# A change to a kernel

A Trainium2 kernel in raw Bass. Each change is traced through the code before it is run; then its result is given, and at the end why.

## The inputs

The reference program's inputs, by name, type and shape:

~~~text
L0_attn_a_x: float32 [2, 1024, 128]
L0_attn_a_wq: float32 [128, 1024]
L0_attn_a_wk: float32 [128, 256]
L0_attn_a_wv: float32 [128, 256]
L0_attn_a_wo: float32 [1024, 128]
L0_attn_b_W_qkv: float32 [128, 3072]
L0_attn_b_W_out: float32 [1024, 128]
L0_ffn_wqkv: float32 [2, 128, 1536]
L0_ffn_q_scale: float32 [2, 64]
L0_ffn_k_scale: float32 [2, 64]
L0_ffn_wo: float32 [2, 512, 128]
L0_ffn_ln_g: float32 [2, 128]
L0_ffn_ln_b: float32 [2, 128]
L0_ffn_w1: float32 [2, 128, 682]
L0_ffn_b1: float32 [2, 682]
L0_ffn_w2: float32 [2, 341, 128]
L0_ffn_b2: float32 [2, 128]
L1_attn_a_w_qkv: float32 [128, 384]
L1_attn_a_b_qkv: float32 [384]
L1_attn_a_w_proj: float32 [128, 128]
L1_attn_a_b_proj: float32 [128]
L1_attn_b_ln1_g: float32 [128]
L1_attn_b_ln1_b: float32 [128]
L1_attn_b_Wqkv: float32 [128, 384]
L1_attn_b_bqkv: float32 [384]
L1_attn_b_Wo: float32 [128, 128]
L1_attn_b_bo: float32 [128]
L1_attn_b_ln2_g: float32 [128]
L1_attn_b_ln2_b: float32 [128]
L1_attn_b_W1: float32 [128, 512]
L1_attn_b_b1: float32 [512]
L1_attn_b_W2: float32 [512, 128]
L1_attn_b_b2: float32 [128]
L1_ffn_gate_w: bfloat16 [32, 128]
L1_ffn_bias: float32 [32]
L1_ffn_W1: bfloat16 [32, 128, 64]
L1_ffn_W3: bfloat16 [32, 128, 64]
L1_ffn_W2: bfloat16 [32, 64, 128]
L1_ffn_sw1: bfloat16 [64, 128]
L1_ffn_sw3: bfloat16 [64, 128]
L1_ffn_sw2: bfloat16 [128, 64]
L2_attn_a_Wq: float32 [128, 128]
L2_attn_a_bq: float32 [128]
L2_attn_a_Wk: float32 [128, 128]
L2_attn_a_bk: float32 [128]
L2_attn_a_Wv: float32 [128, 128]
L2_attn_a_bv: float32 [128]
L2_attn_b_Wq: float32 [128, 128]
L2_attn_b_bq: float32 [128]
L2_attn_b_Wk: float32 [128, 128]
L2_attn_b_bk: float32 [128]
L2_attn_b_Wv: float32 [128, 128]
L2_attn_b_bv: float32 [128]
L2_attn_b_Wo: float32 [128, 128]
L2_attn_b_bo: float32 [128]
L2_ffn_W1: float32 [512, 128]
L2_ffn_b1: float32 [512]
L2_ffn_W2: float32 [128, 512]
L2_ffn_b2: float32 [128]
L2_ffn_scale: float32 []
L3_attn_a_k: float32 [1, 512, 128]
L3_attn_a_v: float32 [1, 512, 128]
L3_attn_a_scale_factor: float32 [1]
L3_attn_a_dropout_p: float32 [1]
L3_attn_b_W_dq: float32 [64, 128]
L3_attn_b_W_uq: float32 [128, 64]
L3_attn_b_W_dkv: float32 [64, 128]
L3_attn_b_W_uk: float32 [128, 64]
L3_attn_b_W_uv: float32 [128, 64]
L3_attn_b_W_o: float32 [128, 128]
L3_ffn_q_node_w: float32 [15, 128]
L3_ffn_q_node_b: float32 [15]
L3_ffn_q_w1: float32 [16, 128, 64]
L3_ffn_q_b1: float32 [16, 64]
L3_ffn_q_w2: float32 [16, 64, 128]
L3_ffn_q_b2: float32 [16, 128]
L3_ffn_k_node_w: float32 [15, 128]
L3_ffn_k_node_b: float32 [15]
L3_ffn_k_w1: float32 [16, 128, 64]
L3_ffn_k_b1: float32 [16, 64]
L3_ffn_k_w2: float32 [16, 64, 128]
L3_ffn_k_b2: float32 [16, 128]
L3_ffn_v_node_w: float32 [15, 128]
L3_ffn_v_node_b: float32 [15]
L3_ffn_v_w1: float32 [16, 128, 64]
L3_ffn_v_b1: float32 [16, 64]
L3_ffn_v_w2: float32 [16, 64, 128]
L3_ffn_v_b2: float32 [16, 128]
~~~

## The kernel

This version passes the check below. Parts that the changes do not touch are left out, as marked.

~~~python
from contextlib import ExitStack, contextmanager
import numpy as np
import concourse.bass as bass
from concourse import mybir
F32 = mybir.dt.float32
BF16 = mybir.dt.bfloat16
ALU = mybir.AluOpType
ACT = mybir.ActivationFunctionType
AX_X = mybir.AxisListType.X
P = 128
S = 1024
NT = S // P
HALF = 512
NH = S // HALF
# ... lines 15 to 18 left out
QPH = HALF // P
# ... lines 20 to 33 left out
        self.QS, self.KS = sb("q_pieces", [P, 4, S], BF16), sb("k_pieces", [P, 4, S], BF16)
        self.T1, self.T2 = sb("turned", [P, S]), sb("squares", [P, S])
# ... lines 36 to 38 left out
        self.coef64 = sb("piece_coefs64", [P, 3])
# ... lines 40 to 49 left out
        self.rest = self.HT[:, 0:2, :]
# ... lines 51 to 81 left out
        self.before = sb("before", [P, P])
# ... lines 83 to 85 left out
        self.first = sb("first_rows", [P, 3, P], BF16)
# ... lines 87 to 89 left out
        self.PS = ctx.enter_context(nc.psum_tensor("psum", [P, 8, HALF], F32))
    def banks(self, first, n=2):
# ... lines 92 to 117 left out
        def _(sp):
            for dst, src in todo:
                sp.dma_start(dst[:], src).then_inc(loaded, 16)
            sp.dma_start(c.H[:, 0:6, :], d["c_masks"]).then_inc(loaded, 16)
            sp.dma_start(c.Y[:, 0:3, :], d["c_first"]).then_inc(loaded, 16)
            sp.dma_start(c.onehot[96:100, :], d["c_ident"][0:4, 0:4]).then_inc(loaded, 16)
        @block.vector
        def _(dve):
            dve.memset(c.ones[:, :], 1.0).then_inc(const_set, 1)
            dve.memset(c.negmax_row[:, :, :], 0.0).then_inc(const_set, 1)
            dve.memset(c.carry[0][:, :], 0.0).then_inc(const_set, 1)
            dve.memset(c.carry[1][:, :], 0.0).then_inc(const_set, 1)
            dve.wait_ge(loaded, 16 * (len(todo) + 3))
            dve.tensor_copy(c.identb[:, :], c.ident[:, :]).then_inc(const_set, 1)
            dve.tensor_copy(c.masks[:, :, :], c.H[:, 0:6, :]).then_inc(const_set, 1)
            dve.tensor_copy(c.first[:, :, :], c.Y[:, 0:3, :]).then_inc(const_set, 1)
# ... lines 134 to 136 left out
        def _(sp):
            sp.dma_start(c.X[:, :, :], one(c.dram["x"], b).rearrange("(t p) d -> p t d", p=P)).then_inc(loaded, 16)
            sp.wait_ge(loaded, 16)
# ... lines 140 to 142 left out
        def _(sp):
            sp.dma_start(one(c.dram["out"], b).rearrange("(t p) d -> p t d", p=P), c.X[:, :, :]).then_inc(stored, 16)
            sp.wait_ge(stored, 16)
# ... lines 146 to 148 left out
        def _(dve):
            dve.tensor_tensor(target[:, :, :], target[:, :, :], part, ALU.add).then_inc(added, 1)
# ... lines 151 to 153 left out
        def _(dve):
            dve.tensor_copy(c.H[:, :, 0:64], src[:, :, 0:64]).then_inc(done, 1)
            dve.memset(c.H[0:1, 0:1, 64:P], 0.0).then_inc(done, 1)
        @block.sync
        def _(sp):
            sp.dma_start(c.H[1:P, :, 64:P], src[0:P - 1, :, 64:P]).then_inc(moved, 16)
            sp.dma_start(c.H[0:1, 1:NT, 64:P], src[P - 1:P, 0:NT - 1, 64:P]).then_inc(moved, 16)
            sp.wait_ge(moved, 32)
def norm_and_turn(c, src, norm=None, gains=None, shift=False):
    with c.stage("ln_loaded", "ln_stats_done", "ln_aggr_done", "ln_root", "ln_rstd_done",
# ... lines 164 to 169 left out
            def _(sp):
                sp.dma_start(c.gcols[:, 0:2], gains).then_inc(loaded, 16)
# ... lines 172 to 188 left out
        def _(pe):
            for t in range(NT):
                if norm is not None:
                    pe.wait_ge(normed, t + 1)
                pe.transpose(tiles[:, t, :], src_t[:, t, :], c.ident[:, :]).then_inc(turned, 1)
        @block.scalar
        def _(act):
# ... lines 196 to 206 left out
            for h in range(NH):
                act.wait_ge(turned, (h + 1) * (NT // NH))
                part = c.XT[:, h * HALF:(h + 1) * HALF]
# ... lines 210 to 232 left out
        def _(dve):
            dve.memset(c.VA[:, :, :], 1.0).then_inc(ones_set, 1)
def project(c, w, heads, bias=None, rope=None, xpos=None):
    turned = rope is not None or xpos is not None
    slots = 5 if turned else 3
    with c.stage("w_loaded", "projected", "rope_one", "rope_two", "rope_sum", "squared", "norm_summed",
# ... lines 239 to 251 left out
        def _(sp):
            sp.dma_start(c.W[:, 0:slots, :], w).then_inc(loaded, 16)
            if bias is not None:
                cols, row = bias
                sp.dma_start(c.bcols[:, 0:slots - 1], cols).then_inc(b_loaded, 16)
                sp.dma_start(c.vbias[:, :], row.partition_broadcast(P)).then_inc(b_loaded, 16)
# ... lines 258 to 350 left out
def attend(c, heads, out_at):
    units = [(h, half) for h in range(heads.n) for half in range(NH)]
    QPH = HALF // P
    pitch = P // heads.n
    work = []
    for u, (h, half) in enumerate(units):
        for k in range(heads.key_tiles):
            cols = [q - half * QPH for q in range(half * QPH, (half + 1) * QPH)
# ... lines 359 to 361 left out
    first = [min(i for i, x in enumerate(work) if x[0] == u) for u in range(len(units))] + [len(work)]
    RING = QPH + 1
    first_index = {32: 0, 64: 1, 128: 2}[pitch]
    with c.stage("rows_ready", "rows_read", "scores_ready", "probs_ready", "pv_done",
# ... lines 366 to 373 left out
        def _(pe):
# ... lines 375 to 421 left out
            def weighted(n):
# ... lines 423 to 427 left out
                for j in range(lo, hi):
                    bank, col = o_at(j)
# ... lines 430 to 451 left out
        def _(act):
            for n, (u, k, lo, hi) in enumerate(work):
                act.wait_ge(scores_ready, n + 1)
                if n >= 3:
                    act.wait_ge(pv_done, n - 2)
                act.activation(c.probs[:, n % 3, lo * P:hi * P], c.PS[:, 4 + n % 2, lo * P:hi * P], ACT.Exp,
                               scale=heads.scale).then_inc(probs_ready, 1)
        @block.vector
        def _(dve):
# ... lines 461 to 474 left out
            def divide(u):
# ... lines 476 to 484 left out
                if d < P:
                    dve.reciprocal(c.rden[:, :, :], o[:, :, d:d + 1]).then_inc(rden_done, 1)
                    dve.wait_ge(rden_done, u + 1)
                    dve.tensor_tensor(out_at(h, half), o[:, :, 0:d], c.rden[:, :, :].to_broadcast([P, QPH, d]),
                                      ALU.mult).then_inc(out_done, 1)
# ... lines 490 to 502 left out
def project_out(c, target, w, bias=None):
    with c.stage("wo_loaded", "ctx_turned", "ctx_out", "y_ready", "y_added") as \
            (block, loaded, turned, ctx_out, y_ready, y_added):
        @block.sync
        def _(sp):
            sp.dma_start(c.WO[:, :], w).then_inc(loaded, 16)
            if bias is not None:
                sp.dma_start(c.vbias[:, :], bias.partition_broadcast(P)).then_inc(loaded, 16)
        @block.tensor
        def _(pe):
            for t in range(NT):
                pe.transpose(c.tiles(0)[:, t, :], c.CTX[:, t, :], c.ident[:, :]).then_inc(turned, 1)
            pe.wait_ge(loaded, 32 if bias is not None else 16)
            for t in range(NT):
                if t % (NT // NH) == 0:
                    pe.wait_ge(ctx_out, t // (NT // NH) + 1)
                pe.matmul(c.tiles(2)[:, t, :], c.CT[:, t * P:(t + 1) * P], c.WO[:, :],
                          start=True, stop=True).then_inc(y_ready, 1)
        @block.scalar
        def _(act):
            for h in range(NH):
                act.wait_ge(turned, (h + 1) * (NT // NH))
                act.activation(c.CT[:, h * HALF:(h + 1) * HALF], c.PS[:, h, :], ACT.Copy).then_inc(ctx_out, 1)
        @block.vector
        def _(dve):
            if bias is not None:
                dve.wait_ge(loaded, 32)
                dve.tensor_tensor(target[:, :, :], target[:, :, :], c.vbias[:, None, :].to_broadcast([P, NT, P]),
                                  ALU.add).then_inc(y_added, 1)
                dve.wait_ge(y_added, 1)
            for h in range(NH):
                dve.wait_ge(y_ready, (h + 1) * (NT // NH))
                t = slice(h * (NT // NH), (h + 1) * (NT // NH))
                dve.tensor_tensor(target[:, t, :], target[:, t, :], c.tiles(2)[:, t, :], ALU.add).then_inc(y_added, 1)
def head_norms(c, w, scales):
    n_heads = w.shape[-1] // 64
    with c.stage("w_loaded", "scales_loaded", "natural_ready", "square_done", "square_summed", "norm_root", "norm_clip", "norm_inv") as \
# ... lines 540 to 544 left out
        def _(sp):
            sp.dma_start(w_sb, w).then_inc(loaded, 16)
            sp.dma_start(c.gcols[:, :], scales).then_inc(scales_loaded, 16)
            sp.wait_ge(scales_loaded, 16)
        @block.tensor
        def _(pe):
            pe.wait_ge(loaded, 16)
            for t in range(NT):
                if t >= 4:
                    pe.wait_ge(squared, t - 3)
                for h in range(NH):
                    mm = pe.matmul(c.PS[:, 2 * (t % 4) + h, :], c.XT[:, t * P:(t + 1) * P],
                                   w_sb[:, h * HALF:(h + 1) * HALF], start=True, stop=True)
                mm.then_inc(natural, 1)
        @block.scalar
        def _(act):
            for t in range(NT):
                act.wait_ge(natural, t + 1)
                if t >= 2:
                    act.wait_ge(summed, t - 1)
                act.activation(squares[t % 2], c.banks(2 * (t % 4)), ACT.Square).then_inc(squared, 1)
            act.wait_ge(summed, NT)
            act.activation(norms, norms, ACT.Sqrt).then_inc(root, 1)
        @block.vector
        def _(dve):
            for t in range(NT):
                dve.wait_ge(squared, t + 1)
                dve.tensor_reduce(c.gates[:, t, 0:n_heads], squares[t % 2].rearrange("p (h d) -> p h d", d=64),
                                  AX_X, ALU.add).then_inc(summed, 1)
            dve.wait_ge(root, 1)
            dve.tensor_scalar(norms, norms, 1e-12, None, ALU.max).then_inc(clipped, 1)
            dve.wait_ge(clipped, 1)
            dve.reciprocal(norms, norms).then_inc(inverted, 1)
    turn_gates(c, n_heads, tokens=False)
class PairPrep:
    SEMS = ("w_loaded", "projected", "turn_one", "turn_two", "turn_done", "turn_sum", "top_done", "rest_done",
            "piece2_done", "pieces_done", "v_ready", "v_out", "sel_cast", "norm_rows")
    PARTS = 8
    def __init__(self, c, w, sets, rope, xpos, sel, sems, alone=False):
        self.c, self.w, self.sets, self.rope, self.xpos, self.sel = c, w, sets, rope, xpos, sel
        self.alone = alone
        (self.w_loaded, self.projected, self.turn_one, self.turn_two, self.turn_done, self.turn_sum, self.top_done,
         self.rest_done, self.piece2_done, self.pieces_done, self.v_ready, self.v_out, self.sel_cast,
         self.norm_rows) = sems
        self.turned = rope is not None or xpos is not None
        self.per_item = 2 if self.turned else 1
        self.slots = 4 * self.per_item + 1
        self.sel_rows = None if sel is None else sel.shape[1]
        self.loads = 1 if sel is None else 2
        self.xs = (c.QT[:, 0:HALF], c.QT[:, HALF:S], c.KT[:, 0:HALF])
        self.tops = (c.QB[:, 0:HALF], c.QB[:, HALF:S])
        self.steps = [("part", t) for t in range(self.PARTS)]
        self.steps += [("flush", self.PARTS), ("values", 0), ("flush", self.PARTS + 1), ("values", 1)]
    def item(self, T):
        n = T % self.PARTS // 2
        return n, n // 2, n % 2, slice(T % 2 * HALF, (T % 2 + 1) * HALF)
    def bank(self, T):
        return (2 + 2 * (T % 2 if self.alone else 0)) if self.turned else 2 + T % 2
    def load(self, sp, pair):
        c = self.c
        sp.dma_start(c.W[:, 0:self.slots, :], one(self.w, pair)).then_inc(self.w_loaded, 16)
        if self.sel is not None:
            sp.dma_start(c.SEL[0:self.sel_rows, :, :], one(self.sel, pair)).then_inc(self.w_loaded, 16)
    def tensor(self, pe, s, kind, t, loaded):
        c, T = self.c, self.PARTS * s + t
        if kind == "part":
            n, h, side, cols = self.item(T)
            if t == 0:
                if loaded:
                    pe.wait_ge(self.w_loaded, 16 * loaded)
                if s:
                    pe.wait_ge(self.v_out, 2 * s)
            elif self.turned and not (self.alone and t == 1):
# ... lines 618 to 620 left out
            if not self.turned and t >= 2:
                pe.wait_ge(self.rest_done, T - 1)
            for x in range(self.per_item):
                mm = pe.matmul(c.PS[:, self.bank(T) + x, :], c.W[:, self.per_item * n + x, :], c.XT[:, cols],
                               start=True, stop=True)
            mm.then_inc(self.projected, 1)
            if self.xpos is not None:
                pe.wait_ge(self.sel_cast, s + 1)
                if T:
                    pe.wait_ge(self.turn_sum, T)
                pe.matmul(c.PS[:, 1, :], c.selb[0:self.sel_rows, n, :], c.gatesT[0:self.sel_rows, cols],
                          start=True, stop=True).then_inc(self.norm_rows, 1)
        elif kind == "values":
            last = self.PARTS * (s + 1)
            pe.wait_ge(self.turn_sum if self.turned else self.rest_done, last)
# ... lines 636 to 638 left out
            mm.then_inc(self.v_ready, 1)
    def scalar(self, act, s, kind, t):
        c, T, last = self.c, self.PARTS * s + t, self.PARTS * (s + 1)
        q_pieces, k_pieces = self.sets[s][0:2]
        if kind == "part":
            n, h, side, cols = self.item(T)
            act.wait_ge(self.turn_sum if self.turned else self.projected, T + 1)
            source = self.xs[T % 3] if self.turned else c.PS[:, self.bank(T), :]
            if side == 0:
                if T >= 2:
                    act.wait_ge(self.rest_done, T - 1)
                act.activation(self.tops[T % 2], source, ACT.Copy, scale=c.coef64[:, 0:1]).then_inc(self.top_done, 1)
            else:
                act.activation(k_pieces[0][:, h, cols], source, ACT.Copy).then_inc(self.top_done, 1)
        if kind == "part" or (kind == "flush" and T == last):
            if t:
                R = T - 1
                n, h, side, cols = self.item(R)
                act.wait_ge(self.rest_done, R + 1)
                dst = q_pieces[0] if side == 0 else k_pieces[1]
                act.activation(dst[:, h, cols], self.xs[R % 3], ACT.Copy).then_inc(self.piece2_done, 1)
        if kind == "values":
            act.wait_ge(self.v_ready, 2 * s + t + 1)
            act.activation(self.values(s)[:, 4 * t:4 * t + 4].rearrange("p t (h w) -> p t h w", h=2)[:, :, :, 0:64],
                           c.PS[:, 2 + t, :].rearrange("p (t h w) -> p t h w", h=2, w=64), ACT.Copy
                           ).then_inc(self.v_out, 1)
    def values(self, s):
        at = 130 * self.sets[s][2]
        return self.c.VA[:, :, at:at + 130]
    def vector(self, dve, s, kind, t, loaded):
        c, T = self.c, self.PARTS * s + t
        q_pieces, k_pieces = self.sets[s][0:2]
        first, last = self.PARTS * s, self.PARTS * (s + 1)
        if kind == "part" and t == 0 and self.sel is not None:
            if loaded:
                dve.wait_ge(self.w_loaded, 16 * loaded)
            if s:
                dve.wait_ge(self.norm_rows, first)
            dve.tensor_copy(c.selb[0:self.sel_rows, :, :], c.SEL[0:self.sel_rows, :, :]).then_inc(self.sel_cast, 1)
        if kind == "part" and self.turned:
            n, h, side, cols = self.item(T)
            x, straight, across = self.xs[T % 3], c.PS[:, self.bank(T), :], c.PS[:, self.bank(T) + 1, :]
            dve.wait_ge(self.projected, T + 1)
            if T >= 3:
                dve.wait_ge(self.pieces_done, T - 2)
            if self.xpos is None:
                dve.tensor_tensor(x, straight, self.rope[:, 0, cols], ALU.mult).then_inc(self.turn_one, 1)
                if T:
                    dve.wait_ge(self.turn_sum, T)
                dve.tensor_tensor(c.T1[:, 0:HALF], across, self.rope[:, 1, cols], ALU.mult).then_inc(self.turn_two, 1)
                dve.wait_ge(self.turn_one, T + 1)
                dve.wait_ge(self.turn_two, T + 1)
                dve.tensor_tensor(x, x, c.T1[:, 0:HALF], ALU.add).then_inc(self.turn_sum, 1)
            else:
                dve.scalar_tensor_tensor(x, straight, c.gcols[:, 2 * side:2 * side + 1], self.xpos[:, 2 * side, cols],
                                         ALU.mult, ALU.mult).then_inc(self.turn_one, 1)
                if T:
                    dve.wait_ge(self.turn_done, T)
                dve.scalar_tensor_tensor(c.T1[:, 0:HALF], across, c.gcols[:, 2 * side + 1:2 * side + 2],
                                         self.xpos[:, 2 * side + 1, cols], ALU.mult, ALU.mult
                                         ).then_inc(self.turn_two, 1)
                dve.wait_ge(self.turn_one, T + 1)
                dve.wait_ge(self.turn_two, T + 1)
                dve.tensor_tensor(x, x, c.T1[:, 0:HALF], ALU.add).then_inc(self.turn_done, 1)
                dve.wait_ge(self.turn_done, T + 1)
                dve.wait_ge(self.norm_rows, T + 1)
                dve.tensor_tensor(x, x, c.PS[:, 1, :], ALU.mult).then_inc(self.turn_sum, 1)
        if kind == "part" or kind == "flush":
            R = T - 1
            if first <= R < last:
                n, h, side, cols = self.item(R)
                x = self.xs[R % 3]
                source = x if self.turned else c.PS[:, self.bank(R), :]
                dve.wait_ge(self.top_done, R + 1)
                if not self.turned and R >= 3:
                    dve.wait_ge(self.pieces_done, R - 2)
                if side == 0:
                    dve.tensor_tensor(x, source, self.tops[R % 2], ALU.subtract).then_inc(self.rest_done, 1)
# ... lines 717 to 733 stand in the diff
        self.banks = 1 if heads.mode == "window" else 2
        self.uses = uses = []
        for x, (u, p, half, h) in enumerate(units):
            for j in range(QPH):
                lo, hi = heads.sees(half * QPH + j)
                if heads.mode != "window":
                    uses += [(x, j, k, min(QPH, hi - k), (k - lo) // QPH) for k in range(lo, hi, QPH)]
                elif j % 2 == 0:
                    uses.append((x, j, None, None, 0))
            uses.append((x, None, None, None, None))
        self.last = [max(i for i, use in enumerate(uses) if use[0] == x) for x in range(len(units))]
        self.chunks = [max(use[4] or 0 for use in uses if use[0] == x) + 1 for x in range(len(units))]
    def of(self, x):
        return list(range(self.last[x - 1] + 1 if x else 0, self.last[x]))
    def scores(self, pe, i, rows_ready, rows_read):
        c, heads = self.c, self.heads
        x, j, k, count, _ = self.uses[i]
        u, p, half, h = self.units[x]
        q_pieces, k_pieces = self.sets[p][0:2]
# ... lines 753 to 755 left out
        if heads.mode == "window":
            for n, tile in enumerate((q, q + 1)):
                for m, k in enumerate((max(tile - 1, 0), tile)):
                    out = c.PS[:, i % self.banks, (2 * n + m) * P:(2 * n + m + 1) * P]
                    pe.matmul(out, q_pieces[0][:, h, tile * P:(tile + 1) * P],
                              k_pieces[0][:, h, k * P:(k + 1) * P], start=True, stop=False)
# ... lines 762 to 766 left out
        while done < count:
# ... lines 768 to 772 left out
            mm = pe.matmul(out, q_pieces[0][:, h, q * P:(q + 1) * P],
                           k_pieces[0][:, h, (k + done) * P:(k + done + n) * P], start=True, stop=masked is None)
# ... lines 775 to 778 left out
    def turn(self, pe, x, rows_ready, maxima_done):
        c, i, u = self.c, self.last[x], self.units[x][0]
# ... lines 781 to 787 left out
        x, j, _, count, chunk = self.uses[i]
# ... lines 789 to 795 left out
    def combine(self, dve, x, rows_read, maxima_done):
        c, u = self.c, self.units[x][0]
        dve.wait_ge(rows_read, self.last[x])
        dve.tensor_reduce(c.negmax[:, u % 2, :], c.rowmax[:, u % 2, 0, :, 0:self.chunks[x]], AX_X, ALU.max,
                          negate=True).then_inc(maxima_done, 1)
    def keep_row(self, dve, x, rows_ready, rows_read):
        c, i, u = self.c, self.last[x], self.units[x][0]
        dve.wait_ge(rows_ready, i + 1)
        dve.tensor_copy(c.negmax_row[0:1, u % 2, :], c.PS[0:1, i % self.banks, :]).then_inc(rows_read, 1)
def pair_sets(c, order):
# ... lines 806 to 810 left out
    return [both[n] for n in order]
def first_pair(c, heads, w, rope, xpos, sel):
    maxima = PairMaxima(c, heads, [(0, 0, 0, 0)], pair_sets(c, (0,)))
    with c.stage("ones_set", "rows_ready", "rows_read", "maxima_done", *PairPrep.SEMS) as \
            (block, ones_set, rows_ready, rows_read, maxima_done, *prep_sems):
        prep = PairPrep(c, w, pair_sets(c, (0,)), rope, xpos, sel, prep_sems, alone=True)
        @block.sync
        def _(sp):
            prep.load(sp, 0)
            sp.wait_ge(prep.v_ready, 2)
            if sel is not None:
                sp.wait_ge(prep.sel_cast, 1)
            prep.load(sp, 1)
            sp.wait_ge(prep.w_loaded, 2 * 16 * prep.loads)
        @block.tensor
        def _(pe):
            for kind, t in prep.steps:
                prep.tensor(pe, 0, kind, t, prep.loads)
            pe.wait_ge(prep.pieces_done, prep.PARTS)
            for i in maxima.of(0):
                maxima.scores(pe, i, rows_ready, rows_read)
            maxima.turn(pe, 0, rows_ready, maxima_done)
        @block.scalar
        def _(act):
            for kind, t in prep.steps:
# ... lines 836 to 841 stand in the diff
            for kind, t in prep.steps:
                prep.vector(dve, 0, kind, t, prep.loads)
            for i in maxima.of(0):
                maxima.reduce(dve, i, rows_ready, rows_read)
            maxima.combine(dve, 0, rows_read, maxima_done)
            maxima.keep_row(dve, 0, rows_ready, rows_read)
def attend_pairs(c, heads, start, n, more, w, rope=None, xpos=None, sel=None, target=None, wo=None):
# ... lines 849 to 852 left out
    sets = pair_sets(c, [p % 2 for p in range(n + 1)])
    maxima = PairMaxima(c, heads, [(u, *units[u]) for u in range(1, U)] + [(U, n, 0, 0)] * more, sets)
    work = []
    for u, (p, half, h) in enumerate(units):
        for k in range(heads.key_tiles):
            cols = [j for j in range(QPH) if heads.sees(half * QPH + j)[0] <= k < heads.sees(half * QPH + j)[1]]
            if cols:
                work.append((u, k, cols[0], cols[-1] + 1))
    first = [min(i for i, x in enumerate(work) if x[0] == u) for u in range(U)] + [len(work)]
# ... lines 862 to 864 left out
    with c.stage("rows_ready", "rows_read", "maxima_done", "scores_ready", "probs_ready", "pv_done",
# ... lines 866 to 869 left out
        prep = PairPrep(c, w, sets[1:], rope, xpos, sel, prep_sems)
        order = []
        reduced = 0
        def take_rows(upto):
            nonlocal reduced
            while reduced < upto:
                if maxima.uses[reduced][1] is not None:
                    order.append(("reduce", reduced))
                reduced += 1
        for u in range(U):
            count = first[u + 1] - first[u]
            if u % 4 == 0:
                pair, prep_place, projected, turned, shortened = u // 4, 0, 0, 0, 0
                steps = prep.steps if pair < n_prepared else []
# ... lines 884 to 887 left out
            for step in range(first[u], first[u + 1]):
                at = step - first[u]
                order.append(("scores", step))
# ... lines 891 to 934 left out
        def _(sp):
# ... lines 936 to 939 left out
            for s in range(n_loads):
                sp.wait_ge(prep.v_ready, 2 * (s + 1))
                if sel is not None:
                    sp.wait_ge(prep.sel_cast, s + 1)
                prep.load(sp, start + 2 + s)
            sp.wait_ge(prep.w_loaded, 16 * prep.loads * n_loads)
        @block.tensor
        def _(pe):
            def scores(n):
                u, k, lo, hi = work[n]
                p, half, h = units[u]
                q_pieces, k_pieces = sets[p][0:2]
                if n >= 2:
                    pe.wait_ge(probs_ready, n - 1)
                if n == first[u] and u:
                    pe.wait_ge(rows_read, maxima.last[u - 1] + 1)
# ... lines 956 to 1004 left out
                                   start=True, stop=True)
                mm.then_inc(y_ready, 1)
            for kind, x in order:
                if kind == "scores":
                    scores(x)
                elif kind == "row_scores":
                    for p in range(n_prepared):
                        if x == maxima.of(4 * p + 3)[0]:
                            pe.wait_ge(prep.pieces_done, (p + 1) * prep.PARTS)
                    maxima.scores(pe, x, rows_ready, rows_read)
                elif kind == "turn_maxima":
                    maxima.turn(pe, x, rows_ready, maxima_done)
                elif kind == "weighted":
                    u = work[x][0]
                    if x == first[u] and u % 4 == 0 and u:
                        pe.wait_ge(prep.v_out, 2 * (u // 4))
                    weighted(x)
                elif kind == "project":
                    prep.tensor(pe, *x, prep.loads * x[0])
                elif kind == "turn_context":
                    turn_context(x)
                elif kind == "project_context":
                    project_context(x)
        @block.scalar
        def _(act):
# ... lines 1030 to 1046 left out
            for kind, x in order:
                if kind == "scores":
                    probs(x)
                elif kind == "shorten":
                    if x[1:] == ("values", 0) and x[0]:
                        act.wait_ge(pv_done, first[4 * x[0]])
# ... lines 1053 to 1058 stand in the diff
                p, half, h = units[u]
                dve.wait_ge(pv_done, first[u + 1])
                if u:
                    dve.wait_ge(out_done, u)
                if u >= 4:
                    dve.wait_ge(ctx_turned, u // 2 - 1)
# ... lines 1065 to 1067 left out
                dve.tensor_tensor(c.CTX[:, half * QPH:(half + 1) * QPH, 64 * h:64 * h + 64], o[:, :, 0:64],
                                  c.rden[:, :, :].to_broadcast([P, QPH, 64]), ALU.mult).then_inc(out_done, 1)
            def add_out(e):
                p, half = e // 2, e % 2
                dve.wait_ge(y_ready, e + 1)
                if rows_mode:
                    for h in range(2):
                        at = 64 * h + 32 * half
                        tile = c.X[at:at + 32, bass.ds(start + p, 1), :].rearrange("p z d -> p (z d)")
                        ins = dve.tensor_tensor(tile, tile, c.PS[at:at + 32, 7, 0:P], ALU.add)
# ... lines 1078 to 1081 left out
                part = target[:, half * QPH:(half + 1) * QPH, :]
                dve.tensor_tensor(part, part, c.PS[:, 7, :].rearrange("p (t d) -> p t d", d=P), ALU.add
                                  ).then_inc(y_added, 1)
            for kind, x in order:
                if kind == "reduce":
                    maxima.reduce(dve, x, rows_ready, rows_read)
                elif kind == "combine":
                    maxima.combine(dve, x, rows_read, maxima_done)
                elif kind == "turn_maxima":
                    maxima.keep_row(dve, x, rows_ready, rows_read)
                elif kind == "turn":
                    prep.vector(dve, *x, prep.loads * x[0])
                elif kind == "divide":
                    divide(x)
                elif kind == "add_out":
# ... lines 1097 to 1114 left out
def load_group(c, sp, place, head, loaded):
    q_rows, k_rows = place
    for a in range(3):
# ... lines 1118 to 1121 left out
        k_pieces = c.dram["k_pieces"][bass.ds(head, 4)].rearrange("j c d s -> (c d) j s")
        sp.dma_start(k_rows[24 * a:24 * a + 24, :, :], k_pieces).then_inc(loaded, 16)
    return 12
def project8(c, w, bias, rope):
    turned = rope is not None
# ... lines 1127 to 1132 left out
    with c.stage("w_loaded", "b_loaded", "projected", "turn_one", "turn_two", "whole", "top_done", "rest_done",
# ... lines 1134 to 1138 left out
        def _(sp):
# ... lines 1140 to 1144 left out
            for side in range(2):
                for n in range(3):
                    if n == 0:
                        sp.wait_ge(top_done, side + 1)
                    if n == 1:
                        sp.wait_ge(mid_done, side + 1)
                    if n == 2:
                        sp.wait_ge(pieces_done, side + 1)
# ... lines 1153 to 1174 left out
        def _(dve):
# ... lines 1176 to 1180 left out
            for side in range(2):
# ... lines 1182 to 1184 left out
                if turned:
                    across = c.banks(2 * per_side * side + 2)
                    dve.scalar_tensor_tensor(out, straight, c.bcols[:, 2 * side:2 * side + 1], rope[:, 0, :],
                                             ALU.add, ALU.mult).then_inc(turn_one, 1)
                    if side:
                        dve.wait_ge(whole, side)
                    dve.scalar_tensor_tensor(c.T1[:, :], across, c.bcols[:, 2 * side + 1:2 * side + 2],
                                             rope[:, 1, :], ALU.add, ALU.mult).then_inc(turn_two, 1)
                    dve.wait_ge(turn_one, side + 1)
                    dve.wait_ge(turn_two, side + 1)
                    dve.tensor_tensor(out, out, c.T1[:, :], ALU.add).then_inc(whole, 1)
                elif bias is not None:
                    dve.tensor_scalar(out, straight, c.bcols[:, side:side + 1], None, ALU.add).then_inc(whole, 1)
                else:
                    dve.tensor_copy(out, straight).then_inc(whole, 1)
            for side in range(2):
                out = sides[side][:, :]
                dve.wait_ge(top_done, side + 1)
                dve.tensor_tensor(out, out, pieces[:, side, 0, :], ALU.subtract).then_inc(rest_done, 1)
                dve.wait_ge(mid_done, side + 1)
                dve.tensor_tensor(pieces[:, side, 2, :], out, pieces[:, side, 1, :], ALU.subtract
                                  ).then_inc(pieces_done, 1)
# ... lines 1207 to 1209 left out
            for t in range(NT):
                v_from = c.tiles(v_bank)[:, t, :].rearrange("p (h e) -> p h e", e=8)
                if bias is None:
                    dve.tensor_copy(v[:, t], v_from).then_inc(v_out, 1)
                else:
                    dve.tensor_tensor(v[:, t], v_from, c.vbias[:, :].rearrange("p (h e) -> p h e", e=8), ALU.add
                                      ).then_inc(v_out, 1)
# ... lines 1217 to 1235 left out
class RowMaxima:
    def __init__(self, c, heads, units, sets):
        self.c, self.heads, self.units, self.sets = c, heads, units, sets
# ... lines 1239 to 1245 left out
        self.last = [max(i for i, use in enumerate(uses) if use[0] == x) for x in range(len(units))]
# ... lines 1247 to 1249 left out
    def scores(self, pe, i, rows_ready, rows_read):
# ... lines 1251 to 1257 left out
        bank = 6 + i % 2
# ... lines 1259 to 1269 left out
    def turn(self, pe, x, rows_ready, maxima_done):
# ... lines 1271 to 1296 left out
        def _(pe):
            for i in maxima.of(0):
                maxima.scores(pe, i, rows_ready, rows_read)
            maxima.turn(pe, 0, rows_ready, maxima_done)
        @block.vector
        def _(dve):
            maxima.reduce(dve, 0, rows_ready, rows_read, maxima_done)
def attend_two_groups(c, heads, two):
    sets = q_k_sets(c)
# ... lines 1306 to 1309 left out
    for u, (gg, half) in enumerate(units):
        for k in range(heads.key_tiles):
            cols = [j for j in range(QPH) if heads.sees(half * QPH + j)[0] <= k < heads.sees(half * QPH + j)[1]]
            if cols:
                work.append((u, k, cols[0], cols[-1] + 1))
    first = [min(i for i, x in enumerate(work) if x[0] == u) for u in range(U)] + [len(work)]
    group_v = [b[:, 0:NT * 60].rearrange("p (t w) -> p t w", w=60) for b in (c.T1, c.T2)]
    with c.stage("second_loaded", "first_loaded", "v_copied", "rows_ready", "rows_read", "maxima_done",
# ... lines 1318 to 1321 left out
        def _(sp):
            load_group(c, sp, sets[1], 8 * two + 4, second_loaded)
            sp.wait_ge(scores_ready, 2 * first[2])
            n = load_group(c, sp, sets[0], 8 - 8 * two, first_loaded)
            sp.wait_ge(first_loaded, 16 * n)
        @block.tensor
        def _(pe):
            def scores(n, pair):
# ... lines 1330 to 1337 left out
                for hh in range(2):
                    h = 2 * pair + hh
                    bank = 2 * (m % 2) + hh
# ... lines 1341 to 1442 left out
def mlp(c, target, w1, b1, w2, b2, chunks, gated, batch_weights=False):
    with c.stage("mlp_loaded", "mlp_b_loaded", "up_done", "gelu_done", "hidden_done", "down_done", "mlp_added") as \
            (block, loaded, b_loaded, up, gelu, hidden, down, added):
        n_up = chunks * (2 if gated else 1)
        steps = [(k, h) for k in range(chunks) for h in range(NH)]
        W1, W2 = (c.W1E, c.W2E) if batch_weights else (c.W1, c.W2)
        @block.sync
        def _(sp):
            if not batch_weights:
                sp.dma_start(W1[:, 0:n_up, :], w1).then_inc(loaded, 16)
                sp.dma_start(W2[:, 0:chunks, :], w2).then_inc(loaded, 16)
            sp.dma_start(c.bcols[:, 0:n_up], b1).then_inc(b_loaded, 16)
            sp.dma_start(c.vbias[:, :], b2.partition_broadcast(P)).then_inc(b_loaded, 16)
# ... lines 1456 to 1473 left out
        def _(act):
            act.wait_ge(b_loaded, 32)
            for n, (k, h) in enumerate(steps):
                act.wait_ge(up, n + 1)
                gate = k + chunks * int(gated)
                act.activation(c.HT[:, k, h * HALF:(h + 1) * HALF], c.PS[:, 2 * (n % 3) + int(gated), :],
                               ACT.Gelu, bias=c.bcols[:, gate:gate + 1]).then_inc(gelu, 1)
        @block.vector
        def _(dve):
# ... lines 1483 to 1485 left out
            if gated:
                for n, (k, h) in enumerate(steps):
                    dve.wait_ge(gelu, n + 1)
                    part = c.HT[:, k, h * HALF:(h + 1) * HALF]
# ... lines 1490 to 1496 left out
def experts(c, w, w2, sel, rows, n_pairs, bias=None, add_tokens=None, add_turned=None):
    routed = bias is None
    ups = 2 if routed else 1
    steps = [(i, h) for i in range(n_pairs) for h in range(NH)]
    sel_bf = c.selb
    with c.stage("pair_loaded", "sel_loaded", "w2_loaded", "bias_loaded", "sel_cast", "w2_cast", "pair_up", "pair_act", "pair_gated",
# ... lines 1503 to 1505 left out
        def _(sp):
            sp.dma_start((c.EWB if routed else c.EW)[:, 0:n_pairs, 0:ups, :], w).then_inc(loaded, 16)
            sp.dma_start(c.SEL[0:rows, 0:n_pairs, :], sel).then_inc(sel_loaded, 16)
            sp.dma_start((c.EW2B if routed else c.EW2)[:, 0:n_pairs, :], w2).then_inc(w2_loaded, 16)
            if not routed:
                sp.dma_start(c.bcols[:, 0:n_pairs], bias).then_inc(bias_loaded, 16)
        @block.tensor
        def _(pe):
            def ups_of(n):
                i, h = steps[n]
                cols = slice(h * HALF, (h + 1) * HALF)
# ... lines 1517 to 1551 left out
        def _(act):
            if not routed:
                act.wait_ge(bias_loaded, 16)
            for n, (i, h) in enumerate(steps):
# ... lines 1556 to 1558 left out
                part = c.HT[:, i % 2, h * HALF:(h + 1) * HALF]
# ... lines 1560 to 1564 left out
        def _(dve):
# ... lines 1566 to 1570 left out
            for n, (i, h) in enumerate(steps):
                part = c.HT[:, i % 2, h * HALF:(h + 1) * HALF]
# ... lines 1573 to 1577 left out
            for h in range(NH):
# ... lines 1579 to 1583 left out
                else:
                    cols = slice(h * HALF, (h + 1) * HALF)
# ... lines 1586 to 1591 left out
def turn_gates(c, rows, exact=False, tokens=True):
    n = 1 if exact else 3
    with c.stage("gate_piece", "gates_turned", "gates_out", "x_piece") as (block, piece, turned, out_done, x_piece):
        out = c.banks(0).bitcast(BF16)
        @block.vector
        def _(dve):
# ... lines 1598 to 1610 left out
            if not exact and tokens:
                x1, x2, x3 = (c.QS[:, i, :] for i in range(3))
                rest = c.HT[:, 0, :]
# ... lines 1614 to 1621 left out
        def _(pe):
            pe.wait_ge(piece, 1 if exact else 4)
            for t in range(NT):
                pe.transpose(out[0:n * rows, t * P:(t + 1) * P], c.gate_pieces[:, t, 0:n * rows],
                             c.identb[:, :]).then_inc(turned, 1)
        @block.scalar
        def _(act):
            act.wait_ge(turned, NT)
            act.activation(c.gatesT[0:n * rows, :], out[0:n * rows, 0:S], ACT.Copy).then_inc(out_done, 1)
# ... lines 1631 to 1638 left out
        def _(sp):
            sp.dma_start(c.gate_w[:, :], d["moe_gate"]).then_inc(loaded, 16)
            sp.dma_start(c.ebias[:, :], d["moe_bias"].partition_broadcast(P)).then_inc(loaded, 16)
        @block.gpsimd
        def _(pool):
            pool.wait_ge(loaded, 32)
            pool.tensor_copy(c.W1[:, 0, 0:EXPERTS], c.gate_w[:, :]).then_inc(cast_done, 1)
# ... lines 1646 to 1665 left out
        def _(act):
            act.wait_ge(logits, 1)
            act.activation(score, c.PS[:, 0, 0:NT * EXPERTS].rearrange("p (t e) -> p t e", e=EXPERTS),
                           ACT.Sigmoid).then_inc(sigm, 1)
# ... lines 1670 to 1713 left out
        def _(sp):
            sp.dma_start(c.W1[:, 0, 0:LEAVES - 1], node_w).then_inc(loaded, 16)
            sp.dma_start(c.node_bias[:, :], node_b.partition_broadcast(P)).then_inc(loaded, 16)
        @block.tensor
        def _(pe):
            pe.wait_ge(loaded, 32)
            for t in range(NT):
                out = c.PS[:, 0, t * LEAVES:t * LEAVES + LEAVES - 1]
                mm = pe.matmul(out, c.XT[:, t * P:(t + 1) * P], c.W1[:, 0, 0:LEAVES - 1], start=True, stop=True)
            mm.then_inc(nodes, 1)
# ... lines 1724 to 1752 left out
def leaf_bias(c, b2, turned=None, tokens=None):
# ... lines 1754 to 1756 left out
        def _(sp):
            sp.dma_start(b2s, b2).then_inc(loaded, 16)
# ... lines 1759 to 1770 left out
        def _(dve):
            dve.tensor_copy(c.T1[0:LEAVES, :], c.gatesT[0:LEAVES, :]).then_inc(wide, 1)
        @block.scalar
        def _(act):
            act.wait_ge(done, 1)
            if turned is not None:
                act.activation(turned[:, :], c.banks(0), ACT.Copy).then_inc(out_done, 1)
            else:
                act.activation(tokens, c.tiles(0), ACT.Copy).then_inc(out_done, 1)
# ... lines 1780 to 1782 left out
        def _(act):
            act.activation(c.QB[:, :], c.QT[:, :], ACT.Copy).then_inc(short_q, 1)
        @block.vector
        def _(dve):
            dve.tensor_copy(c.KB[:, 0:keys], c.KT[:, 0:keys]).then_inc(short_k, 1)
# ... lines 1788 to 1824 left out
        def _(sp):
            sp.dma_start(c.W1[:, 0:4, :], d["l2f_w1"]).then_inc(loaded, 16)
            sp.dma_start(c.W2[:, :, :], d["l2f_w2"]).then_inc(loaded, 16)
            sp.dma_start(c.odd[:, 8:9], d["l2f_scale"].partition_broadcast(P)).then_inc(loaded, 16)
        @block.tensor
        def _(pe):
            for j in range(8):
                pe.matmul(c.tiles(0)[:, j, :], c.pick8[:, j, :], c.Y[:, 0, :], start=True, stop=True).then_inc(rows, 1)
# ... lines 1833 to 1863 left out
        def _(sp):
            sp.dma_start(c.W1[:, 0:4, :], d["l3a_k"].rearrange("(t p) d -> p t d", p=P)).then_inc(loaded, 16)
            sp.dma_start(c.VA[:, 0:4, 0:P], d["l3a_v"].rearrange("(t p) d -> p t d", p=P)).then_inc(v_in, 16)
            sp.wait_ge(v_in, 16)
        @block.vector
        def _(dve):
            dve.wait_ge(loaded, 16)
            for t in range(4):
                dve.tensor_scalar(c.W1E[:, t, :], c.W1[:, t, :], c.XT[:, 256 * t:256 * t + 1], None,
                                  ALU.mult).then_inc(k_scaled, 1)
        @block.tensor
        def _(pe):
            for t in range(4):
                pe.wait_ge(k_scaled, t + 1)
                pe.transpose(c.PS[:, 0, t * P:(t + 1) * P], c.W1E[:, t, :], c.ident[:, :]).then_inc(turned, 1)
        @block.scalar
        def _(act):
            act.activation(c.QT[:, :], c.XT[:, :], ACT.Copy).then_inc(k_out, 1)
            act.wait_ge(turned, 4)
            act.activation(c.KT[:, 0:keys], c.PS[:, 0, :], ACT.Copy).then_inc(k_out, 1)
# ... lines 1884 to 1891 left out
    for name, turned in (("q", c.QT), ("k", c.KT), ("v", None)):
# ... lines 1893 to 1910 left out
        def _(sp):
            for dst, src in ((dq, "dq"), (uqT, "uqT"), (dkv, "dkv"), (uk, "uk"), (uv, "uv"), (woT, "woT")):
                sp.dma_start(dst, d[f"l3b_{src}"]).then_inc(loaded, 16)
# ... lines 1914 to 1949 left out
                def _(sp):
                    sp.dma_start(c.wrows, d["l0b_wo"]).then_inc(loaded, 16)
                    sp.wait_ge(loaded, 16)
# ... lines 1953 to 2008 left out
        for item in range(4):
# ... lines 2010 to 2117 left out
def kernel(**inputs):
# ... lines 2119 to 2122 left out
    for name, value in {**layouts({k: np.asarray(v) for k, v in inputs.items()}), **constants()}.items():
        value = np.ascontiguousarray(value)
        arrays[f"in_{name}"] = value
        dram[name] = nc.dram_tensor(f"in_{name}", value.shape, mybir.dt.from_np(value.dtype), kind="ExternalInput").ap()
    dram["q_pieces"] = nc.dram_tensor("q_pieces_by_piece", (3, 16, 8, S), BF16).ap()
    dram["k_pieces"] = nc.dram_tensor("k_pieces_by_head", (16, 3, 8, S), BF16).ap()
    dram["out"] = nc.dram_tensor("out", (2, S, P), F32, kind="ExternalOutput").ap()
    network(nc, dram)
    return _run(nc, [arrays], core_ids=[0]).results[0]["out"]
~~~

## The check

Each version is built for the chip and then run in the instruction-level simulator with its race detector on. The run must end, and the outputs must be finite and agree with the reference within bounds. A version can fail by a data race, a semaphore race, a deadlock, NaN or inf, wrong values, a read of memory that it has not written, or a refusal by the build. The simulator fills memory that was never written with NaN and refuses most reads of bytes that still belong to an earlier tile.

## Change 1, to the kernel above

~~~diff
--- before.py
+++ after.py
@@ -717,17 +717,19 @@
                 else:
                     dve.scalar_tensor_tensor(x, k_pieces[0][:, h, cols], c.coef64[:, 2:3], source,
                                              ALU.mult, ALU.add).then_inc(self.rest_done, 1)
-            R = T - 2
-            if first <= R < last:
-                n, h, side, cols = self.item(R)
-                x = self.xs[R % 3]
-                dve.wait_ge(self.piece2_done, R + 1)
-                if side == 0:
-                    dve.scalar_tensor_tensor(q_pieces[1][:, h, cols], q_pieces[0][:, h, cols], c.coef64[:, 1:2], x,
-                                             ALU.mult, ALU.add).then_inc(self.pieces_done, 1)
-                else:
-                    dve.tensor_tensor(k_pieces[2][:, h, cols], x, k_pieces[1][:, h, cols],
-                                      ALU.subtract).then_inc(self.pieces_done, 1)
+    def gpsimd(self, pool, s, kind, t):
+        c, R = self.c, self.PARTS * s + t - 2
+        q_pieces, k_pieces = self.sets[s][0:2]
+        if kind in ("part", "flush") and self.PARTS * s <= R < self.PARTS * (s + 1):
+            n, h, side, cols = self.item(R)
+            x = self.xs[R % 3]
+            pool.wait_ge(self.piece2_done, R + 1)
+            if side == 0:
+                pool.scalar_tensor_tensor(q_pieces[1][:, h, cols], q_pieces[0][:, h, cols], c.coef64[:, 1:2], x,
+                                          ALU.mult, ALU.add).then_inc(self.pieces_done, 1)
+            else:
+                pool.tensor_tensor(k_pieces[2][:, h, cols], x, k_pieces[1][:, h, cols],
+                                   ALU.subtract).then_inc(self.pieces_done, 1)
 class PairMaxima:
     def __init__(self, c, heads, units, sets):
         self.c, self.heads, self.units, self.sets = c, heads, units, sets
@@ -836,6 +838,10 @@
                 if kind == "values":
                     act.wait_ge(ones_set, 1)
                 prep.scalar(act, 0, kind, t)
+        @block.gpsimd
+        def _(pool):
+            for kind, t in prep.steps:
+                prep.gpsimd(pool, 0, kind, t)
         @block.vector
         def _(dve):
             dve.memset(c.VA[:, :, :], 1.0).then_inc(ones_set, 1)
@@ -1053,6 +1059,11 @@
                     prep.scalar(act, *x)
                 elif kind == "turn_context":
                     context_out(x)
+        @block.gpsimd
+        def _(pool):
+            for kind, x in order:
+                if kind == "turn":
+                    prep.gpsimd(pool, *x)
         @block.vector
         def _(dve):
             def divide(u):
~~~

### Trace

1. The diff, hunk by hunk.
 - Hunk 1 removes the `R = T - 2` tail of `PairPrep.vector`: the wait on `piece2_done`, the write of `q_pieces[1]` or `k_pieces[2]`, and the `pieces_done` increment. It adds `PairPrep.gpsimd` with the same two instructions on the Pool queue. It touches `xs[R % 3]` (QT and KT halves), `q_pieces[0:2]`, `k_pieces[1:3]` and `coef64`. No PSUM bank and no allocation changes.
 - Hunk 2 adds a `@block.gpsimd` loop over `prep.steps` in `first_pair`, with s = 0.
 - Hunk 3 adds a `@block.gpsimd` loop over `order` in `attend_pairs`, taking the "turn" entries.

2. Loop trips. `prep.steps` is part 0..7, flush 8, values 0, flush 9, values 1. With s = 0, `R = self.PARTS * s + t - 2` gives -2 and -1 for parts 0 and 1, which are rejected. It gives 0..5 for parts 2..7, then 6 for flush 8 and 7 for flush 9. The values kinds are excluded by `kind in ("part", "flush")`. Eight increments result. With s = 1, t = 0 gives R = 6 and t = 1 gives R = 7. Both fail `self.PARTS * s <= R`, since the bound is 8, so nothing is done twice. Part 2 gives 8 and flush 9 gives 15. The totals 8 and 16 match `(p + 1) * prep.PARTS` and `pe.wait_ge(prep.pieces_done, prep.PARTS)`. The same "turn" tuples drive `prep.vector(dve, *x, prep.loads * x[0])`, so `prep.gpsimd(pool, *x)` receives s, kind and t in the right places.

3. Does the Pool read finished data? For R = 0 it waits for `piece2_done` >= 1. ScalarE increments that on `act.activation(dst[:, h, cols], self.xs[R % 3], ACT.Copy)`, which came after `act.wait_ge(self.rest_done, R + 1)`. `rest_done` sits on the DVE instruction that wrote x. So x is ordered through DVE, ScalarE and Pool. On side 0 the ScalarE copy wrote `q_pieces[0]`, and on side 1 it wrote `k_pieces[1]`. Those are exactly the Pool's other tensor inputs, under the same h and cols. Each increment is attached to the producing instruction. The reads close for R = 7 in the same way, at value 8.

4. Where does `coef64` come from? It is allocated among the constants. ScalarE already reads column 0 and DVE column 2 in these stages without a local wait, and nothing in either stage writes it. The lines of the constant load and of the barrier in `stage` are left out. The vector removal itself shows DVE read column 1 at the same place with no wait inside the stage, and the Pool's first read comes even after a ScalarE increment that follows ScalarE's own read of column 0. The order therefore passes through engines that already read the same tensor.

5. Can DVE overwrite x while the Pool still reads it? Formerly the read and the overwrite were on one queue. Turned case, T = 3: DVE writes xs[0] after `dve.wait_ge(self.pieces_done, T - 2)`, value 1, which means R = 0, the last user of xs[0]. At T = 8 (s = 1, t = 0) the slot is 2, the last user is R = 5, and the wait is 6. At T = 9 the slot is 0, the last user is R = 6, and the wait is 7. Unturned case: the rest at R = 3 writes xs[0] after `pieces_done` >= R - 2 = 1. At R = 8 the wait is 6, covering R = 5. Every reuse is covered, with one in-order incrementer.

6. A Pool caution: the Trainium skill, in its GPSIMD reference, states that consecutive Pool instructions are not a barrier between Q7 cores when one reads partitions another core wrote. Here `q_pieces[1]` and `k_pieces[2]` are never read by the Pool, and all operands stay in their own partitions. A completed instruction has its semaphore raised only when all eight cores are done, so `pieces_done` covers all 128 partitions of that instruction. The hazard does not arise.

7. What did the removed `piece2_done` wait give DVE? It told DVE that ScalarE had finished reading x in the piece-2 copy. DVE's next write of that slot waits on `pieces_done` for the same R, which the Pool raises only after `piece2_done` >= R + 1. That ordering survives transitively. The `tops` halves are written by ScalarE after `rest_done`, and T1 belongs to DVE, so neither depended on it. `top_done` still guards ScalarE's read of xs before DVE's in-place subtract.

8. Can the Pool overwrite pieces that PE still reads? `sets` alternate. In `attend_pairs`, s = 0 writes pair 1's set and s = 1 writes pair 2's, which is pair 0's. PE reads pair 0's set in units 0..3. The "project" entry of s = 1 is issued by PE in pair 1's part of `order`, since pair is `u // 4`, and the skill says matmuls complete in program order. The chain is projected at T = 8, then DVE or ScalarE, then `rest_done`, then `piece2_done` 9, then the Pool's write at R = 8. The Pool is therefore behind the old readers. For s = 0, pair 1's set has no reader in this stage until `pieces_done` >= 8 is met before `maxima.of(4 * p + 3)[0]`. In `first_pair` PE waits for 8 before any row scores.

9. Can ScalarE overwrite `q_pieces[0]` or `k_pieces[1]` while the Pool reads? Within one s the (h, cols) regions differ: T = 0,1 is item 0's two halves, T = 2,3 item 1, and so on. The next writer of the same set is two pairs later. PE waited for the intervening `pieces_done` count before reading the set, and the later projections follow on that queue.

10. Deadlock? The Pool waits only on `piece2_done`. DVE at part T needs Pool R = T - 3, which needs ScalarE's copy at step T - 2, which needs `rest_done` T - 2, given by DVE at step T - 2. That is two DVE steps earlier, even at T = 3 (DVE step 1). In the unturned case DVE step T handles the rest R = T - 1 and needs pieces for T - 4, further back. At the end flush 9 needs only ScalarE's flush 8 copy. DVE waits on strictly less than before in program position, so no cycle appears.

11. Operand legality. The GPSIMD cannot touch PSUM. x is a QT or KT half, the pieces are the SBUF sets and `coef64` is an SBUF `[P, 3]` tensor, so no PSUM operand is present, not even in the unturned case, where x rather than the bank is read. `tensor_tensor` on this engine is named by the skill. For `scalar_tensor_tensor` with a per-partition scalar, the Trainium skill does not say whether the Pool takes it. This is the one question left open. The shared port with DVE is an exclusive lock that costs time, not data.

12. Neighbours and block exit. The Pool queue gains only these instructions in the printed lines. The final increments are awaited by PE in `first_pair` (8), and in `attend_pairs` at each prepared pair's first row scores, so none is outstanding unobserved. Whether the left-out lines hold another gpsimd body is not shown.

13. Weighing. No race, count error or cycle was found. The riskiest new access is the Pool's read of `xs[R % 3]` against DVE's rewrite three items later, closed by `dve.wait_ge(self.pieces_done, T - 2)` and by the `R - 2` wait in the unturned case. The remaining risk is a build refusal of `pool.scalar_tensor_tensor`, which no printed line establishes. The forecast is a pass.

Verdict before the run: it passes the check (chance of passing: 77 in 100).

### Result

The version was refused by the build.

~~~text
ValueError: I-360: Engine Pool is invalid for TensorScalarPtr instruction. Must be DVE. A scalar_tensor_tensor runs only on the Vector engine (DVE), and the compiler refuses the program. Use nc.vector.scalar_tensor_tensor
  line 1111, in attention64: first_pair(c, heads, w, rope, xpos, sel)
  line 841, in first_pair: @block.gpsimd
  line 844, in _: prep.gpsimd(pool, 0, kind, t)
  line 728, in gpsimd: pool.scalar_tensor_tensor(q_pieces[1][:, h, cols], q_pieces[0][:, h, cols], c.coef64[:, 1:2], x,
~~~

## Trying a fix

Steps 11 and 13 left this refusal open. I-360 names line 728, the side 0 `pool.scalar_tensor_tensor` reached from `first_pair`. The Pool needs another form of it: two `tensor_tensor` instructions, ordered by their own semaphore, so that `pieces_done` keeps one in-order incrementer and one count per item.

~~~diff
--- before.py
+++ after.py
@@ -579,5 +579,5 @@
 class PairPrep:
     SEMS = ("w_loaded", "projected", "turn_one", "turn_two", "turn_done", "turn_sum", "top_done", "rest_done",
-            "piece2_done", "pieces_done", "v_ready", "v_out", "sel_cast", "norm_rows")
+            "piece2_done", "pieces_done", "v_ready", "v_out", "sel_cast", "norm_rows", "piece_scaled")
     PARTS = 8
     def __init__(self, c, w, sets, rope, xpos, sel, sems, alone=False):
@@ -586,5 +586,5 @@
         (self.w_loaded, self.projected, self.turn_one, self.turn_two, self.turn_done, self.turn_sum, self.top_done,
          self.rest_done, self.piece2_done, self.pieces_done, self.v_ready, self.v_out, self.sel_cast,
-         self.norm_rows) = sems
+         self.norm_rows, self.piece_scaled) = sems
         self.turned = rope is not None or xpos is not None
         self.per_item = 2 if self.turned else 1
@@ -726,6 +726,9 @@
             pool.wait_ge(self.piece2_done, R + 1)
             if side == 0:
-                pool.scalar_tensor_tensor(q_pieces[1][:, h, cols], q_pieces[0][:, h, cols], c.coef64[:, 1:2], x,
-                                          ALU.mult, ALU.add).then_inc(self.pieces_done, 1)
+                pool.tensor_tensor(q_pieces[1][:, h, cols], q_pieces[0][:, h, cols],
+                                   c.coef64[:, 1:2].to_broadcast([P, HALF]), ALU.mult).then_inc(self.piece_scaled, 1)
+                pool.wait_ge(self.piece_scaled, 2 * (R // 4) + R % 2 + 1)
+                pool.tensor_tensor(q_pieces[1][:, h, cols], q_pieces[1][:, h, cols], x,
+                                   ALU.add).then_inc(self.pieces_done, 1)
             else:
                 pool.tensor_tensor(k_pieces[2][:, h, cols], x, k_pieces[1][:, h, cols],
~~~

Both Pool instructions are now `tensor_tensor`. Side 0 has R = 0, 1, 4, 5, 8, 9, for which the new wait gives 1, 2, 3, 4, 5, 6, and `pieces_done` still rises once per R. The product is held in BF16, which is exact if column 1 of `coef64` holds only zeros and signed powers of two, as is likely. Another risk is that the left-out stage lines of `attend_pairs` do not unpack `PairPrep.SEMS` whole. A pass is expected. Chance of passing: 83 in 100.

The patched version passed the check.

The run confirms that the build takes the `tensor_tensor` pair and that counts, ordering and values hold in the simulator; it was not run on a chip. The patch cures the fault and keeps all the moved work on Pool, giving up a one-instruction side 0. The forecast's list of side 0 omits, among others, R = 12 and 13, whose waits are 7 and 8. Its exact BF16 product rests on left-out values of `coef64`, and the run shows only agreement within bounds.

## Why change 1 failed

Engine legality decides the case, before any schedule or semaphore value matters. The rule comes from the build's message: `scalar_tensor_tensor` is an instruction of the Vector engine alone. Before the change the same side 0 instruction stood on `dve`, and that choice of engine protected it. The side 1 `tensor_tensor` is a different kind and is accepted on Pool.

On a chip. The build refuses this version, so no program exists and nothing reaches a chip.

The trace in hindsight. Step 11 found the deciding question and left it open. Step 13 went wrong: it named the build refusal as the remaining risk and still forecast a pass, at 77 in 100. An instruction without support on the new engine was treated as a small residual risk.

The diff itself showed two different instruction kinds moved by one rename from `dve` to `pool`. Every other printed `scalar_tensor_tensor` is on `dve`. That use does not prove the rule, but it left this call without support.

Step 4 is not refuted: it infers that `coef64` is ready from engines that already read it, while the lines of the load are left out. The counts in steps 2, 5 and 10 recount correctly, though the program that they describe was never built. The patched version keeps `pieces_done` on Pool with one increment per item, and it passed, so the all-Pool ordering was run in that form.

To carry over. When a change moves instructions from one engine to another, check each instruction kind separately for engine legality. A `scalar_tensor_tensor` runs only on the Vector engine, so here it is refused on Pool, while the patched version does the same work there with `tensor_tensor`.
